# A change to a kernel

A Trainium2 kernel in raw Bass. Each change is traced through the code before it is run; then its result is given, and at the end why.

## The inputs

The reference program's inputs, by name, type and shape:

~~~text
x: float32 [6250, 256]
src: int32 [100000]
dst: int32 [100000]
L0_gnn_W: float32 [512, 256]
L0_gnn_b: float32 [256]
L0_mix_t: float32 [4]
L0_mix_w_qkv: float32 [256, 384]
L0_mix_mem_kv: float32 [2, 4, 32, 4]
L0_mix_w_out: float32 [128, 256]
L0_mix_b_out: float32 [256]
L0_mix_g_out: float32 [256]
L0_mix_g_pre: float32 [256]
L0_ffn_Wr: float32 [256, 8]
L0_ffn_br: float32 [8]
L0_ffn_ln_g: float32 [8, 256]
L0_ffn_ln_b: float32 [8, 256]
L0_ffn_W1: float32 [8, 256, 1024]
L0_ffn_b1: float32 [8, 1024]
L0_ffn_W2: float32 [8, 1024, 256]
L0_ffn_b2: float32 [8, 256]
~~~

## The kernel

This version passes the check below. Parts that the changes do not touch are left out, as marked.

~~~python
from contextlib import ExitStack
import concourse.bass as bass
from concourse import mybir
F32 = mybir.dt.float32
BF16 = mybir.dt.bfloat16
F32R = mybir.dt.float32r
I32 = mybir.dt.int32
U32 = mybir.dt.uint32
ALU = mybir.AluOpType
ACT = mybir.ActivationFunctionType
AX = mybir.AxisListType.X
ds = bass.ds
P = 128
N = 6250
D = 256
DC = D // P
NT = (N + P - 1) // P
# ... lines 18 to 20 left out
EFULL, EREST = EDGES // P, EDGES % P
EJ, EP = 7, EROWS // 7
NOWHERE = 1 << 20
STEPS_J = 7
STEP_BLOCK = 8
S_GROUP = 4
BLOCKS = (EFULL + 1 + (NT - 1) + STEP_BLOCK - 1) // STEP_BLOCK
# ... lines 28 to 32 left out
ACCW = D + 2
HEADS, HD = 4, 32
HID = HEADS * HD
MEM = 4
SPLITS = 4
KVW = 2 * HID + 2
EXPERTS, HIDDEN = 8, 1024
HC = HIDDEN // P
MT = 2 * P
# ... lines 42 to 54 left out
    def after(self, ins):
        self.count = self.count + 1
        ins.then_inc(self.sem, 1)
        self.eng.wait_ge(self.sem, self.count)
def until(eng, sem, value):
    if isinstance(value, int) and value <= 0:
        return
    eng.wait_ge(sem, value)
def stand_alone(eng, passed):
    eng.sem_inc(passed, 1)
def repeat(eng, links, body, first, end):
    start = links.count if links else 0
    body(first)
    if end - first <= 1:
        return
    per = (links.count - start) if links else 0
    with eng.Fori(first + 1, end) as i:
        if links:
            links.count = start + (i - first) * per if per else start
# ... lines 74 to 79 stand in the diff
def build_program(nc, x, src, dst, gnn_W, gnn_b, w_qkv, mem_kv, w_out, b_out, g_out, g_pre,
                  Wr, br, ln_g, ln_b, W1, b1, W2, b2, out):
    ctx = ExitStack()
    with ctx:
# ... lines 84 to 91 left out
        def dram(name, shape, dt=F32):
            return nc.dram_tensor(name, shape, dt, kind="Internal").ap()
# ... lines 94 to 96 left out
        s_d = dram("s_d", (NT, P, D))
# ... lines 98 to 108 left out
        def lend(stage, n):
            at = taken[stage]
            taken[stage] += n
            if stage != "a":
                assert at + n <= EXPERTS * HC * D - LATE
                return w2s[:, LATE + at:LATE + at + n]
            if at + n <= LATE:
                return w2s[:, at:at + n]
            at = max(at, LATE)
            taken[stage] = at + n
            at += NT * KVW - LATE
            assert at + n <= EXPERTS * DC * HIDDEN
            return w1s[:, at:at + n]
# ... lines 122 to 133 left out
        w_outs = lend("a", D)
# ... lines 135 to 145 left out
        ek = zs_flat[:, 0:8 * HID].rearrange("p (t d) -> p t d", t=8)
        kmax, kmaxb, kmaxrow, ctxs, ctxT = (xn_flat[:, k * HID:(k + 1) * HID] for k in range(5))
# ... lines 148 to 151 left out
        G = sb("G", [P, STEP_BLOCK, ACCW])
        S, S_r = shared("S", [P, 2, S_GROUP, P])
        S_flat = S[:, :, :, :].rearrange("p a b n -> p (a b n)")
        GW = STEP_BLOCK * ACCW
        G_half = [G, ring[:, 0:GW].rearrange("p (k w) -> p k w", w=ACCW)]
        S_half = [S, ring[:, GW:GW + 2 * S_GROUP * P].rearrange("p (a b n) -> p a b n", a=2, b=S_GROUP)]
# ... lines 158 to 171 left out
        ident = sb("ident", [P, P])
        iota = sb("iota", [P, P])
        before = sb("before", [P, P], BF16)
# ... lines 175 to 177 left out
        r16 = sb("r16", [P, NT])
# ... lines 179 to 183 left out
        cnt = sb("cnt", [P, EXPERTS], BF16)
        used = [0]
        def tiny(n):
# ... lines 187 to 193 stand in the diff
        u_s = lend("b", D)
        bacc = lend("b", HIDDEN)
        bres = lend("b", D)
        b2s = lend("b", D)
        w_qu = lend("b", DC * (HID + D)).rearrange("p (c n) -> p c n", c=DC)
        bg_bc, bo_bc, go_bc, M2, sB = (lend("b", D) for _ in range(5))
        drow_flat = lend("b", P * STEPS_J)[0:1, :]
        acc_at = drow_flat.bitcast(I32)
        cmpb = lend("b", 14 * 32).bitcast(BF16).rearrange("p (j d) -> p j d", j=14)
        sqj = lend("b", D)
        bsplit = lend("b", D // 2).bitcast(BF16)
# ... lines 205 to 208 left out
        ub_low, ub_a, ub_b, ub_acc = ub(w2s[:, 0:2 * RT * D]), ub(lend("c", 2 * RT * D)), ub(lend("c", 2 * RT * D)), ub(acc_flat)
# ... lines 210 to 221 left out
        xe = [inacc(2 * PAYW).rearrange("p (j w) -> p j w", w=PAYW) for _ in range(2)]
        xhi, xlo = ([inacc(DC * MT, acc_r_flat) for _ in range(2)] for _ in range(2))
        w1hi, w1lo = (inacc(DC * HIDDEN, acc_r_flat).rearrange("p (k n) -> p k n", n=HIDDEN) for _ in range(2))
        w1_end = moe_at[0]
        hhi, hlo = (inacc(HC * MT, acc_r_flat) for _ in range(2))
        b1c = [inacc(HC) for _ in range(2)]
        wid = [inacc(4).rearrange("p (j k) -> p j k", k=2) for _ in range(2)]
        nid = [inacc(2).bitcast(I32) for _ in range(2)]
# ... lines 230 to 264 left out
        qm = tiny2(HEADS)
        qsum = tiny2(HEADS)
        rq = tiny2(HEADS)
# ... lines 268 to 281 left out
        rn, nrm, ss6, ratio, nbias, dl, e2, w1, w2 = (tiny3(RT) for _ in range(9))
        ve, sd, rsd = (tiny3(RT, 2) for _ in range(3))
        st6, lg, mx, ix = tiny3(RT, 6), tiny3(RT, 8), tiny3(RT, 8), tiny3(RT, 8)
        mv, ixf, posf = tiny3(RT, 2), tiny3(RT, 2), tiny3(RT, 2)
        posi = [tiny3(RT, 2).bitcast(I32) for _ in range(2)]
# ... lines 287 to 293 left out
        bank = [ctx.enter_context(nc.psum_tensor(f"bank{i}", [P, 512], F32)) for i in range(8)]
        names = """consts_pool consts_dve weights_in neigh_in dve_links act_links sort_links edges_written edges_in
# ... lines 296 to 298 left out
            s_built p_ready acc_done waits_passed
            xa_in kv_mm kv_act kv_dve kmaxT km_ready kmaxrowT kmaxrow_ready mk_exp ek_sub ek_exp ctx_mm
            ctx_ready ctxT_mm ctxT_ready M2_mm M2_ready
            xb_in sb_in qu_mm qu_evac q_sub q_exp q_ready qT_mm qT_sb o_mm o_evac o_nrm bu_ready bu_out u_out
            w1_in w2raw_in w2_split w2_out bf_mm bf_evac fold_done b1_mm late_free w2_in
# ... lines 304 to 308 left out
        pair = {n: [sem(f"{n}{h}") for h in range(2)] for n in (
            "x_in", "var_ready", "ln_sd", "xn_ready", "s_ready", "xnT_mm", "xnT_ready", "z_mm", "z_ready", "z_out", "xnT_out", "s_out",
            "u_in", "b_in", "x1_out", "scattered",
# ... lines 312 to 317 stand in the diff
        W1_FREE = [g for g in range(GROUPS) if GROUP_AT[g] * PAYW < w1_end][-1]
        def part(it, half):
            return 2 * it + half if it else 1
# ... lines 321 to 323 left out
        s_t = s_d.rearrange("t p d -> p t d")
        bu_t = bu_d.rearrange("t p d -> p t d")
        out_t = out.rearrange("(t p) d -> p t d", p=P)
        def moe_tiles(eng, links, body):
            def two(turn):
                body(2 * turn, 0)
                body(2 * turn + 1, 1)
# ... lines 331 to 342 left out
        def load_w2(eng, first, end, done):
            for e in range(first, end):
                eng.dma_start(w2s_r[:, e * HC * D:(e + 1) * HC * D].bitcast(F32R), w2hi_d[e]).then_inc(done, 16)
        def split(eng, links, hi, lo, v):
            links.after(eng.tensor_copy(hi.bitcast(F32R), v))
            return eng.tensor_tensor(lo.bitcast(F32R), v, hi, ALU.subtract)
        SPLIT_AT = EXPERTS + 1
        SPLIT_END = SPLIT_AT + EXPERTS * SPLITS
        block = ctx.enter_context(nc.Block())
        @block.sync
        def _(sp):
            def load_x(i):
                for h in range(2):
                    until(sp, pair["x_in"][h], 16 * i)
# ... lines 357 to 373 left out
            def stores(i, first=False):
                store_unit(i, 0, 6 * i, 3)
                if not first:
# ... lines 377 to 387 left out
            def load_a(t):
                until(sp, s["kv_mm"], t)
# ... lines 390 to 392 left out
            sp.wait_ge(s["kv_mm"], NT)
            sp.dma_start(xTs[:, :], xnT_d[0]).then_inc(s["xb_in"], 16)
            sp.dma_start(sB[:, :], s_d[0]).then_inc(s["sb_in"], 16)
            def store_b(t):
                sp.wait_ge(s["bu_ready"], t + 1)
                sp.dma_start(bu_d[ds(t, 1), :, 0:D].rearrange("o p d -> (o p) d"), b_s).then_inc(s["bu_out"], 16)
            def io_b(t, first=False, last=False):
                if not last:
                    sp.wait_ge(s["qu_mm"], t + 1)
                    sp.dma_start(xTs[:, :], xnT_d[ds(t + 1, 1)].rearrange("o p d -> (o p) d")).then_inc(s["xb_in"], 16)
                sp.wait_ge(s["qu_evac"], t + 1)
                sp.dma_start(bu_d[ds(t, 1), :, D:2 * D].rearrange("o p d -> (o p) d"), u_s).then_inc(s["u_out"], 16)
                if not first:
                    store_b(t - 1)
                    sp.dma_start(sB[:, :], s_d[ds(t, 1)].rearrange("o p d -> (o p) d")).then_inc(s["sb_in"], 16)
            def io_load(t, to, frm):
                io_b(t)
                sp.dma_start(to, frm).then_inc(s["w1_in"], 16)
            def w1_of(e):
                return (w1s[:, ds(e * (DC * HIDDEN), DC * HIDDEN)].rearrange("p (c n) -> p c n", c=DC),
                        W1[ds(e, 1)].rearrange("o (c p) n -> p (o c) n", p=P))
            def store_split(e, q, n):
                sp.wait_ge(s["w2_split"], n + 1)
                for to, frm in ((w2hi_d, w2hi), (w2lo_d, w2lo)):
                    sp.dma_start(to[ds(e, 1), :, q * QW:(q + 1) * QW].rearrange("o p n -> (o p) n"), frm).then_inc(s["w2_out"], 16)
            def io_split(t, q):
                io_b(t)
                n = t - SPLIT_AT
                e = n - q * EXPERTS
                if e > 0:
                    store_split(e - 1, q, n - 1)
                elif q > 0:
                    store_split(EXPERTS - 1, q - 1, n - 1)
                sp.dma_start(w2raw.rearrange("p (c n) -> p c n", n=D),
                             w2_parts[ds(e, 1), q].rearrange("o p c n -> p (o c) n")).then_inc(s["w2raw_in"], 16)
            io_b(0, first=True)
            sp.wait_ge(s["M2_ready"], 1)
            for t in range(1, SPLIT_AT):
                io_load(t, *w1_of(t - 1))
            for t in range(SPLIT_AT, SPLIT_END):
                io_split(t, (t - SPLIT_AT) // EXPERTS)
            io_b(SPLIT_END)
# ... lines 435 to 440 left out
                sp.dma_start(b, bu_t[:, t0:t0 + nt, 0:D]).then_inc(pair["b_in"][g % 2], 16)
            load_ub(0)
            load_ub(1)
            for t in range(SPLIT_END + 1, NT - 1):
                io_b(t)
            io_b(NT - 1, last=True)
            store_b(NT - 1)
            sp.wait_ge(s["u_out"], 16 * NT)
            sp.wait_ge(s["bu_out"], 16 * NT)
            load_ub(2)
            load_ub(3)
            for g in range(GROUPS):
# ... lines 453 to 475 left out
            def load_xe(t, h, turn):
                r = sp.value_load(moetab[0:1, ds(t, 1)], min_val=0, max_val=PADROW)
                until(sp, s["xe_free"], t - 1)
                sp.dma_start(xe[h], bucket_d[ds(r, MT), :].rearrange("(j p) w -> p j w", p=P)).then_inc(pair["xe_in"][h], 16)
            def load_xes(turn):
                for h in range(2):
                    load_xe(2 * turn + h, h, turn)
# ... lines 483 to 485 left out
        def _(pool):
            def iota_f(ap, pattern, base, mult):
                return pool.iota(ap, pattern=pattern, base=base, channel_multiplier=mult, allow_small_or_imprecise_dtypes=True)
# ... lines 489 to 498 left out
            def add_unit(i, h, t0, nt):
                pool.wait_ge(pair["xn_ready"][h], i + 1)
                until(pool, pair["s_out"][h], 16 * i)
                pool.tensor_tensor(ss[h][:, 0:nt, :], x_all[:, ds(t0, nt), :], xn[h][:, 0:nt, :], ALU.add).then_inc(pair["s_ready"][h], 1)
# ... lines 503 to 536 left out
            for step in range(STEP_BLOCK * BLOCKS):
                half, k = step // STEP_BLOCK % 2, step % STEP_BLOCK
# ... lines 539 to 541 left out
                pool.indirect_dma_start(out=G_half[half][:, k, 0:D], out_offset=None, in_=z_d[:, :],
                                        in_offset=bass.IndirectOffsetOnAxis(ap=srcT[:, step:step + 1], axis=0)
                                        ).then_inc(g_in[half][k // S_GROUP], 16)
# ... lines 545 to 572 left out
            def add_y(t, par, j):
# ... lines 574 to 576 left out
                pool.indirect_dma_start(out=out[:, :], out_offset=bass.IndirectOffsetOnAxis(ap=nid[par][:, j:j + 1], axis=0),
                                        in_=ys[par][:, j, :], in_offset=None, compute_op=ALU.add).then_inc(s["y_add"], 16)
# ... lines 579 to 591 left out
        def _(act):
# ... lines 593 to 630 left out
            for to, frm in ((w_qu[:, :, HID:HID + D], gnn_W[0:D, :].rearrange("(c p) n -> p c n", p=P)),
# ... lines 632 to 642 left out
                act.dma_start(to, frm).then_inc(s["weights_in"], 16)
                n_w += 1
            with nc.allow_non_contiguous_dma(reason="small parameters, transposed once"):
# ... lines 646 to 651 left out
                act.dma_start(mv1[:, 0:HID], mem_kv[1].rearrange("h d m -> m (h d)")).then_inc(s["weights_in"], 16)
            assert n_w + 3 * DC + 2 == N_WEIGHTS
            act.wait_ge(s["unsorted_ready"], 2)
            with act.If(act.value_load(flag[0:1, 0:1], min_val=0, max_val=1) > 0):
                act.dma_start(kept_d, edges_d).then_inc(s["edges_kept"], 16)
                act.wait_ge(s["edges_kept"], 16)
                def feed(row):
                    until(act, s["row_out"], 32 * row)
# ... lines 660 to 670 left out
            act.activation(r16[:, :], t49, ACT.Sqrt).then_inc(s["sd_ready"], 1)
            def kv(t):
                act.wait_ge(s["kv_mm"], t + 1)
                act.activation(kv_all[:, ds(t, 1), 0:2 * HID].rearrange("p o w -> p (o w)"), bank[4][:, 0:2 * HID], ACT.Copy,
                               scale=r16[:, ds(t, 1)]).then_inc(s["kv_act"], 1)
# ... lines 676 to 679 left out
            act.activation(mkT[:, :], mkT[:, :], ACT.Exp).then_inc(s["mk_exp"], 1)
            def exp_k(g, nt=8, rows=P):
                act.wait_ge(s["ek_sub"], g + 1)
                act.activation(ek[0:rows, 0:nt, :], ek[0:rows, 0:nt, :], ACT.Exp).then_inc(s["ek_exp"], 1)
            for g in range(6):
                exp_k(g)
# ... lines 686 to 692 stand in the diff
                act.activation(nrmB, ssB, ACT.Sqrt).then_inc(s["o_nrm"], 1)
            def copy_qT(t):
                act.wait_ge(s["qT_mm"], t + 1)
# ... lines 696 to 716 stand in the diff
                    act.wait_ge(s["y_ready"], part(g, first // 3))
                    y = acc[:, t0 + first:t0 + min(first + 3, nt), 0:D]
                    a = act.activation(y, y, ACT.Relu)
# ... lines 720 to 737 left out
            def r_xT(g):
                nt = GROUP_LEN[g]
                until(act, s["lg_mm"], g)
                for half in range((nt + 2) // 3):
                    act.wait_ge(s["xT_mm"], part(g, half))
                    left = min(nt - 3 * half, 3)
                    if left > 2:
                        act.activation(xT6[:, 3 * half + 2, :], bank[2 * half + 1][:, 0:D], ACT.Copy)
                    n = min(left, 2)
                    act.activation(xT6[:, 3 * half:3 * half + n, :], bank[2 * half][:, 0:n * D].rearrange("p (t d) -> p t d", d=D),
                                   ACT.Copy).then_inc(s["xT_ready"], 1)
            def r_e2(g):
                nt = GROUP_LEN[g]
                act.wait_ge(s["pick_ready"], g + 1)
                act.activation(e2[:, 0:nt], dl[:, 0:nt], ACT.Exp).then_inc(s["e2_ready"], 1)
# ... lines 753 to 795 left out
        def _(dve):
# ... lines 797 to 812 left out
            dve.tensor_scalar(ident[:, :], iota[:, :], pcol, None, ALU.is_equal).then_inc(s["consts_dve"], 1)
# ... lines 814 to 817 left out
            def stats(i, h, t0, nt):
# ... lines 819 to 828 left out
                dve.tensor_scalar(mean_rstd[:, 1, ds(t0, nt)], mv6[:, 0:nt, 1], EPS_LN, None, ALU.add).then_inc(pair["var_ready"][h], 1)
# ... lines 830 to 874 left out
            def sort_edges():
# ... lines 876 to 894 left out
                def sort_row(row):
# ... lines 896 to 909 left out
                    dve.tensor_scalar(at_i[:, 1:2], pos_f, float(P), None, ALU.add).then_inc(s["row_pos"], 1)
# ... lines 911 to 917 left out
            def tables():
# ... lines 919 to 939 left out
                dve.tensor_scalar(d128, dcol, float(P), None, ALU.mult).then_inc(s["ecol_ready"], 1)
# ... lines 941 to 949 left out
            dve.tensor_scalar(go_bc[:, :], go_bc[:, :], float(D) ** 0.5, None, ALU.mult).then_inc(s["consts_dve"], 1)
# ... lines 951 to 957 left out
            for j in range(STEPS_J):
                a = dve.tensor_scalar(steps_f[:, j, 1, :], steps_e[:, j, 1, :], d128[:, j:j + 1], None, ALU.subtract)
            a.then_inc(s["stepsf_ready"], 1)
            z_unit(UN - 1, 1, 3)
            for k, tab in ((0, srcT), (1, dstT)):
                to = tab[:, :].rearrange("e (p j) -> e j p", j=STEPS_J)
                for half, (j0, j1) in enumerate(((0, 4), (4, 7))):
                    dve.wait_ge(s["stepT_ready"], 2 * k + half + 1)
                    a = dve.tensor_copy(to[:, j0:j1, :], bank[2 * k + half][:, 0:(j1 - j0) * P].rearrange("e (j p) -> e j p", p=P))
# ... lines 967 to 969 left out
            L.after(dve.tensor_tensor(t49, var49, rstd, ALU.mult))
            L.after(dve.tensor_tensor(t49, t49, rstd, ALU.mult))
            dve.tensor_scalar(t49, t49, float(D), None, ALU.mult).then_inc(s["rstd_ready"], 1)
            dve.wait_ge(s["sd_ready"], 1)
            L.after(dve.tensor_scalar(r16[:, :], r16[:, :], TINY, None, ALU.max))
            L.after(dve.reciprocal(r16[:, :], r16[:, :]))
            dve.tensor_scalar(r16[:, :], r16[:, :], float(D) ** 0.5, None, ALU.mult).then_inc(s["rstd_ready"], 1)
# ... lines 977 to 982 left out
            dve.memset(G_half[1][:, :, D:ACCW], 1.0)
            dve.memset(kmax, -3e38)
            dve.memset(kv_all[:, :, 2 * HID:KVW], 1.0).then_inc(s["consts_dve"], 1)
            dve.wait_ge(s["drow_in"], 16)
            L.after(dve.tensor_scalar(acc_at, drow_flat, float(PAYW), None, ALU.mult))
            def build_S(group, half, slot):
                dve.tensor_tensor(S_half[half][:, slot, :, :], iota[:, :].rearrange("p (o n) -> p o n", o=1).to_broadcast([P, S_GROUP, P]),
                                  dstT[:, ds(S_GROUP * group, S_GROUP)].rearrange("p (g o) -> p g o", o=1).to_broadcast([P, S_GROUP, P]),
                                  ALU.is_equal).then_inc(s["s_built"], 1)
            def walk(i, half, hooks={}):
                _, places = nc.values_load_multi_w_load_instructions(
                    acc_at[0:1, ds(STEP_BLOCK * i, STEP_BLOCK)], engines=[mybir.EngineType.DVE], min_val=0, max_val=NT * PAYW,
                    skip_runtime_bounds_check_because="a count of at most NT tiles, times the width of one")
                for k in range(STEP_BLOCK):
                    step = STEP_BLOCK * i + k
                    if k % S_GROUP == 0:
                        until(dve, s["p_ready"], step - S_GROUP)
                        build_S(2 * i + k // S_GROUP + 2, 1 - half, k // S_GROUP)
# ... lines 1001 to 1007 stand in the diff
            build_S(1, 0, 1)
            L.after(dve.tensor_copy(bres[0:EXPERTS, :], b2s[0:EXPERTS, :]))
            for k in range(3):
                to = brows[32 * k:32 * k + EXPERTS, :]
                L.after(dve.tensor_copy(brows[0:EXPERTS, :] if k == 0 else bsplit[0:EXPERTS, :], bres[0:EXPERTS, :]))
                part_k = brows[0:EXPERTS, :] if k == 0 else bsplit[0:EXPERTS, :]
                if k:
                    dve.tensor_copy(to, part_k)
                if k < 2:
                    L.after(dve.tensor_tensor(bres[0:EXPERTS, :], bres[0:EXPERTS, :], part_k, ALU.subtract))
            dve.wait_ge(s["consts_pool"], 2)
            dve.tensor_copy(acc[:, 0:NT, ID_AT:ID_AT + 1].rearrange("p t o -> p (t o)"), idcol)
            def kmax_tile(t, rows=P):
                dve.wait_ge(s["kv_act"], t + 1)
# ... lines 1022 to 1028 stand in the diff
            L.after(dve.tensor_reduce(km2, kmem, AX, ALU.max))
            L.after(dve.tensor_tensor(km1, km1, km2, ALU.max))
            dve.tensor_copy(kmaxb, km1.to_broadcast([P, HID])).then_inc(s["km_ready"], 1)
            dve.wait_ge(s["kmaxrowT"], 1)
            L.after(dve.tensor_copy(kmaxrow, bank[6][:, 0:P]))
            dve.tensor_tensor(mkT[:, :], mkT[:, :], kmaxrow[0:MEM], ALU.subtract).then_inc(s["kmaxrow_ready"], 1)
            def sub_k(g, nt=8, rows=P):
                until(dve, s["ctx_mm"], g + 0)
                dve.wait_ge(s["kv_act"], NT)
                dve.tensor_tensor(ek[0:rows, 0:nt, :], kv_all[0:rows, ds(8 * g, nt), 0:HID],
                                  kmaxrow[0:rows].rearrange("p (o d) -> p o d", o=1).to_broadcast([rows, nt, HID]),
                                  ALU.subtract).then_inc(s["ek_sub"], 1)
            A2 = NT - 1
            blocks(lambda i, h, turn: walk(i, h, {0: lambda: sub_k(i - A2)}), A2, A2 + 6)
            sub_k(6, 1, TAIL)
            dve.wait_ge(s["ctx_mm"], 7)
            L.after(dve.reciprocal(rS, bank[5][:, HID:HID + 1]))
            dve.scalar_tensor_tensor(out=ctxs, in0=bank[5][:, 0:HID], scalar=rS, in1=headmask,
                                     op0=ALU.mult, op1=ALU.mult).then_inc(s["ctx_ready"], 1)
# ... lines 1048 to 1069 stand in the diff
            def b_o2(t):
                dve.wait_ge(s["o_nrm"], t + 1)
                dve.wait_ge(s["sb_in"], 16 * (t + 1))
                until(dve, s["bu_out"], 16 * t)
                L.after(dve.tensor_scalar(rnB, nrmB, TINY, None, ALU.max))
                L.after(dve.reciprocal(rnB, rnB))
# ... lines 1076 to 1086 stand in the diff
                c = bacc[0:EXPERTS, n * 512:(n + 1) * 512]
                dve.scalar_tensor_tensor(out=c, in0=bank[5][0:EXPERTS, :], scalar=ident[0:EXPERTS, ds(e, 1)],
                                         in1=c, op0=ALU.mult, op1=ALU.add).then_inc(s["bf_evac"], 1)
            def with_split(hooks):
                def more(t):
                    n = t - SPLIT_AT - 1
                    def split_w2():
# ... lines 1094 to 1117 stand in the diff
            L.after(dve.reciprocal(rdeg[:, :], rdeg[:, :]))
            def r_y(g):
                t0, nt = GROUP_AT[g], GROUP_LEN[g]
                dve.wait_ge(pair["u_in"][g % 2], 16 * (g // 2 + 1))
                for tt in range(nt):
                    y = acc[:, t0 + tt, 0:D]
                    a = dve.scalar_tensor_tensor(out=y, in0=y, scalar=rdeg[:, t0 + tt:t0 + tt + 1], in1=ub_of[g][0][:, tt, :],
                                                 op0=ALU.mult, op1=ALU.add)
                    if tt % 3 == 2 or tt == nt - 1:
                        a.then_inc(s["y_ready"], 1)
            def r_x1(g):
# ... lines 1129 to 1133 left out
                for tt in range(nt):
                    x1 = acc[:, t0 + tt, 0:D]
                    a = dve.scalar_tensor_tensor(out=x1, in0=x1, scalar=rn[:, tt:tt + 1], in1=ub_of[g][1][:, tt, :],
                                                 op0=ALU.mult, op1=ALU.add)
# ... lines 1138 to 1146 left out
                dve.tensor_scalar(ve[:, 0:nt, 0:1], mv[:, 0:nt, 1:2], EPS_LN, None, ALU.add)
                dve.tensor_scalar(ve[:, 0:nt, 1:2], mv[:, 0:nt, 1:2], 1.0 + EPS_LN, EPS_LN * EPS_LN, ALU.mult, ALU.add
                                  ).then_inc(s["ve_ready"], 1)
            def r_scale(g):
# ... lines 1151 to 1153 left out
                dve.tensor_tensor(ratio[:, 0:nt].rearrange("p (t o) -> p t o", o=1), sd[:, 0:nt, 1:2], rsd[:, 0:nt, 0:1], ALU.mult)
                dve.scalar_tensor_tensor(out=nbias[:, 0:nt].rearrange("p (t o) -> p t o", o=1), in0=mv[:, 0:nt, 0:1], scalar=-1.0,
                                         in1=rsd[:, 0:nt, 1:2], op0=ALU.mult, op1=ALU.mult).then_inc(s["scale_ready"], 1)
            def r_pick(g):
                nt, tail = GROUP_LEN[g], g == GROUPS - 1
                dve.wait_ge(s["lg_mm"], g + 1)
                L.after(dve.tensor_tensor(lg[:, 0:nt, :], bank[6][:, 0:nt * EXPERTS].rearrange("p (t e) -> p t e", e=EXPERTS),
                                          ratio[:, 0:nt].rearrange("p (t o) -> p t o", o=1).to_broadcast([P, nt, EXPERTS]), ALU.mult))
                L.after(dve.tensor_tensor(lg[:, 0:nt, :], lg[:, 0:nt, :],
                                          br_bc.rearrange("p (o e) -> p o e", o=1).to_broadcast([P, nt, EXPERTS]), ALU.add))
# ... lines 1164 to 1175 left out
                if tail:
                    L.after(dve.memset(picked[:, nt - 1, :], 0.0))
                    L.after(dve.tensor_tensor(picked[0:TAIL, nt - 1, :], oh1[0:TAIL, nt - 1, :], oh2[0:TAIL, nt - 1, :], ALU.add))
                n = nt - 1 if tail else nt
                L.after(dve.tensor_tensor(picked[:, 0:n, :], oh1[:, 0:n, :], oh2[:, 0:n, :], ALU.add))
                dve.tensor_tensor(dl[:, 0:nt], mx[:, 0:nt, 1], mx[:, 0:nt, 0], ALU.subtract).then_inc(s["pick_ready"], 1)
            def r_place(g):
# ... lines 1183 to 1185 left out
                dve.tensor_reduce(dcnt[:, :], picked[:, 0:nt, :].rearrange("p t e -> p e t"), AX, ALU.add)
                dve.wait_ge(s["rank_mm"], g + 1)
                L.after(dve.tensor_tensor(rk[:, 0:nt, :], bank[5][:, 0:nt * EXPERTS].rearrange("p (t e) -> p t e", e=EXPERTS),
                                          eoff.rearrange("p (o e) -> p o e", o=1).to_broadcast([P, nt, EXPERTS]), ALU.add))
                dve.tensor_tensor(wv[:, 0:nt, :], rk[:, 0:nt, :], oh1[:, 0:nt, :], ALU.mult)
                L.after(dve.tensor_tensor(pp[:, 0:nt, :], rk[:, 0:nt, :], oh2[:, 0:nt, :], ALU.mult))
                dve.tensor_reduce(posf[:, 0:nt, 0], wv[:, 0:nt, :], AX, ALU.add)
                L.after(dve.tensor_reduce(posf[:, 0:nt, 1], pp[:, 0:nt, :], AX, ALU.add))
                dve.tensor_copy(posi[g % 2][:, 0:nt, :], posf[:, 0:nt, :])
                dve.tensor_tensor(cnt[:, :], cnt[:, :], dcnt[:, :], ALU.add)
                dve.wait_ge(s["e2_ready"], g + 1)
                L.after(dve.tensor_scalar(w1[:, 0:nt], e2[:, 0:nt], 1.0, None, ALU.add))
                L.after(dve.reciprocal(w1[:, 0:nt], w1[:, 0:nt]))
                L.after(dve.tensor_tensor(w2[:, 0:nt], e2[:, 0:nt], w1[:, 0:nt], ALU.mult))
                def per_row(v):
                    return v[:, 0:nt].rearrange("p (t o) -> p t o", o=1).to_broadcast([P, nt, EXPERTS])
                dve.tensor_tensor(wv[:, 0:nt, :], oh1[:, 0:nt, :], per_row(w1), ALU.mult)
                L.after(dve.tensor_tensor(wt[:, 0:nt, :], oh2[:, 0:nt, :], per_row(w2), ALU.mult))
                dve.tensor_tensor(acc[:, t0:t0 + nt, W_AT:W_AT + EXPERTS], wv[:, 0:nt, :], wt[:, 0:nt, :], ALU.add).then_inc(s["pay_ready"], 1)
# ... lines 1205 to 1210 stand in the diff
            r_x1(0)
            r_scale(0)
            for g in range(1, GROUPS):
# ... lines 1214 to 1226 left out
            dve.tensor_tensor(padpos_i, padpos, cf, ALU.add)
            L.after(dve.tensor_scalar(ci, cf, float(MT - 1), None, ALU.add))
            L.after(dve.tensor_scalar(ci, ci, 8, None, ALU.logical_shift_right))
            L.after(dve.tensor_copy(ntf, ci))
            L.after(dve.tensor_tensor_scan(ce, ones49[:, 0:EXPERTS], ntf, 0.0, ALU.mult, ALU.add))
            L.after(dve.tensor_scalar(dl8, ntf, -float(MT), float(CAP), ALU.mult, ALU.add))
            L.after(dve.scalar_tensor_tensor(out=j8, in0=ce, scalar=pcol, in1=dl8, op0=ALU.is_le, op1=ALU.mult, accum_out=rc))
            L.after(dve.scalar_tensor_tensor(out=j8, in0=ce, scalar=pcol, in1=ones49[:, 0:EXPERTS], op0=ALU.is_le, op1=ALU.mult, accum_out=ec))
            L.after(dve.scalar_tensor_tensor(out=rc, in0=pcol, scalar=float(MT), in1=rc, op0=ALU.mult, op1=ALU.add))
# ... lines 1236 to 1247 left out
            def first_weights(t, q, e):
                dve.wait_ge(s["w1hi_ready"], MOE_PARTS * t + q + 1)
                cols = slice(q * PART, (q + 1) * PART)
                dve.tensor_tensor(w1lo[:, :, cols].bitcast(F32R), w1_part(e, q), w1hi[:, :, cols], ALU.subtract).then_inc(s["w1_ready"], 1)
            def turned(t, par, e):
# ... lines 1253 to 1256 left out
                dve.tensor_tensor(xlo[par].bitcast(F32R), bank[4][:, :], xhi[par], ALU.subtract).then_inc(s["xs_ready"], 1)
# ... lines 1258 to 1268 left out
            def moe(i, par):
# ... lines 1270 to 1279 left out
                for q in range(MOE_PARTS):
                    if in_range(i, 2):
                        first_weights(i + 2, q, e)
                    if in_range(i, 1):
                        dve.wait_ge(s["h_hi"], MOE_PARTS * (i + 1) + q + 1)
                        cols = slice(q * 2 * MT, (q + 1) * 2 * MT)
                        dve.tensor_tensor(hlo[:, cols].bitcast(F32R), raw[q % 2], hhi[:, cols], ALU.subtract).then_inc(s["h_split"], 1)
# ... lines 1287 to 1295 left out
        def _(pe):
# ... lines 1297 to 1346 left out
            for k in range(2):
                for half, (j0, j1) in enumerate(((0, 4), (4, 7))):
                    for j in range(j0, j1):
                        m = pe.transpose(bank[2 * k + half][:, (j - j0) * P:(j - j0 + 1) * P], steps_f[:, j, k, :], ident[:, :])
# ... lines 1351 to 1354 left out
            def follow(spare=7):
                pe.matmul(bank[spare][:, 0:P], before[:, :], ones_b[:, :], start=True, stop=True)
            def walk(i, half, turn, hooks={}):
                if -1 in hooks:
                    hooks[-1]()
                for k in range(STEP_BLOCK):
                    step = STEP_BLOCK * i + k
# ... lines 1362 to 1375 stand in the diff
                for c in range(DC):
                    m = pe.matmul(bank[4][:, 0:2 * HID], xTs[:, c * P:(c + 1) * P], w_kv[:, c, :], start=(c == 0), stop=(c == DC - 1))
                m.then_inc(s["kv_mm"], 1)
            pe.wait_ge(s["consts_dve"], 4)
# ... lines 1380 to 1390 stand in the diff
                pe.wait_ge(s["ek_exp"], g + 1)
                if g == 0:
                    pe.wait_ge(s["kv_act"], NT)
                for j in range(nt):
                    m = pe.matmul(bank[5][:, 0:HID + 2], ek[0:rows, j, :],
                                  kv_all[0:rows, ds(8 * g + j, 1), HID:KVW].rearrange("p o w -> p (o w)"),
                                  start=False, stop=last, skip_group_check=True)
                m.then_inc(s["ctx_mm"], 1)
# ... lines 1399 to 1411 stand in the diff
                until(pe, s["qu_evac"], t)
                for c in range(DC):
                    m = pe.matmul(bank[4][:, 0:HID + D], xTs[:, c * P:(c + 1) * P], w_qu[:, c, :], start=(c == 0), stop=(c == DC - 1))
# ... lines 1415 to 1421 stand in the diff
                pe.matmul(bank[6][:, P:P + D], qT_s, M2[:, :], start=True, stop=True).then_inc(s["o_mm"], 1)
            def bfold(e, n):
                until(pe, s["bf_evac"], 2 * e + n)
                for c in range(DC):
                    m = pe.matmul(bank[5][0:EXPERTS, :], lnb[:, c, :], w1s[:, ds((e * DC + c) * HIDDEN + n * 512, 512)],
                                  start=(c == 0), stop=(c == DC - 1))
# ... lines 1428 to 1451 stand in the diff
                t0, nt = GROUP_AT[g], GROUP_LEN[g]
                for half in range((nt + 2) // 3):
                    pe.wait_ge(s["pay_x"], part(g, half))
                    for tt in range(3 * half, min(3 * half + 3, nt)):
                        at = (tt - 3 * half) % 2 * D
                        for c in range(DC):
                            m = pe.transpose(bank[2 * half + (tt - 3 * half) // 2][:, at + c * P:at + (c + 1) * P],
                                             acc[:, t0 + tt, c * P:(c + 1) * P], ident[:, :])
                    m.then_inc(s["xT_mm"], 1)
                    follow()
            def r_logits(g):
                nt = GROUP_LEN[g]
                for half in range((nt + 2) // 3):
                    pe.wait_ge(s["xT_ready"], part(g, half))
                    for tt in range(3 * half, min(3 * half + 3, nt)):
# ... lines 1467 to 1470 left out
                follow()
            def r_rank(g):
                pe.wait_ge(s["pick_ready"], g + 1)
                for tt in range(GROUP_LEN[g]):
                    to = bank[5][:, tt * EXPERTS:(tt + 1) * EXPERTS]
                    pe.matmul(to, before[:, :], picked[:, tt, :], start=True, stop=False)
                    for b in range(tt):
                        pe.matmul(to, ones_b[:, :], picked[:, b, :], start=False, stop=False)
                    m = pe.matmul(to, ones_b[:, :], cnt[:, :], start=False, stop=True)
                m.then_inc(s["rank_mm"], 1)
                follow()
# ... lines 1482 to 1491 left out
            def turn_x(t, par, turn):
                pe.wait_ge(pair["xe_in"][par], 16 * (turn + 1))
                until(pe, s["xs_ready"], t)
# ... lines 1495 to 1498 left out
            def layer1(t, par, q):
# ... lines 1500 to 1504 left out
                for half in range(2):
                    c = 2 * q + half
                    to = bank[q][:, half * MT:(half + 1) * MT]
# ... lines 1508 to 1514 left out
            def layer2(t, par, q, e):
                n = MOE_PARTS * t + q
                to = [bank[6 + par][:, j * D:(j + 1) * D] for j in range(2)]
# ... lines 1518 to 1563 left out
def kernel(**inputs):
# ... lines 1565 to 1570 left out
    for name in _INS:
        a = _np.ascontiguousarray(inputs[name])
        arrays[f"in_{name}_dram"] = a
        args.append(nc.dram_tensor(f"in_{name}_dram", a.shape, _mybir.dt.from_np(a.dtype), kind="ExternalInput").ap())
# ... lines 1575 to 1578 left out
~~~

## The check

Each version is built for the chip and then run in the instruction-level simulator with its race detector on. The run must end, and the outputs must be finite and agree with the reference within bounds. A version can fail by a data race, a semaphore race, a deadlock, NaN or inf, wrong values, a read of memory that it has not written, or a refusal by the build. The simulator fills memory that was never written with NaN and refuses most reads of bytes that still belong to an earlier tile.

## Change 1, to the kernel above

~~~diff
--- before.py
+++ after.py
@@ -74,6 +74,15 @@
         body(i)
     if links:
         links.count = start + (end - first) * per
+def banks_of_walk(steps, early_end):
+    early, late = (0, 1, 2, 3, 6, 7), (0, 1, 2, 3, 7)
+    used, places = {}, []
+    for step in range(steps):
+        order = early if step < early_end else late
+        b = min(order, key=lambda k: used.get(k, -1))
+        places.append((b, used.get(b, -1) + 1))
+        used[b] = step
+    return places
 def blocks(body, first, end):
     for i in range(first, end):
         body(i, i % 2, i // 2)
@@ -187,7 +196,7 @@
             used[0] += n
             assert used[0] <= 200
             return small[:, used[0] - n:used[0]]
-        q_s = lend("b", HID)
+        q_s = [lend("b", HID) for _ in range(2)]
         qT_s = lend("b", HID)
         o_s = lend("b", D)
         b_s = lend("b", D)
@@ -312,6 +321,7 @@
             "xe_in", "w2l_in")}
         g_in = [[sem(f"g_in{h}{k}") for k in range(STEP_BLOCK // S_GROUP)] for h in range(2)]
         UN = 8
+        WALK = banks_of_walk(STEP_BLOCK * BLOCKS, STEP_BLOCK * (NT - 1))
         def scattered_by(g):
             return 32 * sum(GROUP_LEN[g % 2:g + 1:2])
         SCATTERED = [scattered_by(GROUPS - 1 - (GROUPS - 1 - h) % 2) for h in range(2)]
@@ -686,7 +696,7 @@
             exp_k(6, 1, TAIL)
             def exp_q(t):
                 act.wait_ge(s["q_sub"], t + 1)
-                act.activation(q_s, q_s, ACT.Exp).then_inc(s["q_exp"], 1)
+                act.activation(q_s[t % 2], q_s[t % 2], ACT.Exp).then_inc(s["q_exp"], 1)
             def norm_o(t):
                 act.wait_ge(s["o_evac"], t + 1)
                 L.after(act.activation(sqj, o_s, ACT.Square, accum_out=ssB))
@@ -696,21 +706,21 @@
                 until(act, s["o_mm"], t)
                 act.activation(qT_s, bank[6][:, 0:P], ACT.Copy).then_inc(s["qT_sb"], 1)
             def mix(t):
-                exp_q(t)
-                norm_o(t - 1)
-                copy_qT(t)
+                if t >= 2:
+                    norm_o(t - 2)
+                if 0 < t <= NT:
+                    copy_qT(t - 1)
+                if t < NT:
+                    exp_q(t)
             def mix_and_fold(t):
                 mix(t)
-                j = t - 24
-                if t == 24:
+                j = t - 32
+                if j == 0:
                     act.wait_ge(s["bf_mm"], 2 * EXPERTS)
                 w = w1s[:, ds(j * HIDDEN, HIDDEN)]
                 act.activation(w, w, ACT.Copy, scale=lng[:, ds(j, 1)]).then_inc(s["fold_done"], 1)
-            exp_q(0)
-            copy_qT(0)
-            for t in range(1, NT):
-                (mix_and_fold if 24 <= t < 40 else mix)(t)
-            norm_o(NT - 1)
+            for t in range(NT + 2):
+                (mix_and_fold if 32 <= t < 48 else mix)(t)
             def r_relu(g):
                 t0, nt = GROUP_AT[g], GROUP_LEN[g]
                 for first in range(0, nt, 3):
@@ -1001,7 +1011,7 @@
                     dve.wait_ge(s["p_ready"], step + 1)
                     until(dve, s["acc_done"], step)
                     to = acc_flat[:, ds(places[k], ACCW)]
-                    dve.tensor_tensor(to, to, bank[k % 4][:, 0:ACCW], ALU.add).then_inc(s["acc_done"], 1)
+                    dve.tensor_tensor(to, to, bank[WALK[step][0]][:, 0:ACCW], ALU.add).then_inc(s["acc_done"], 1)
                     if k in hooks:
                         hooks[k]()
             build_S(0, 0, 0)
@@ -1022,7 +1032,8 @@
                 until(dve, s["kv_dve"], t)
                 dve.tensor_tensor(kmax[0:rows], kv_all[0:rows, ds(t, 1), 0:HID].rearrange("p o w -> p (o w)"), kmax[0:rows],
                                   ALU.max).then_inc(s["kv_dve"], 1)
-            blocks(lambda i, h, turn: walk(i, h, {7: lambda: kmax_tile(i)}), 0, NT - 1)
+            blocks(lambda i, h, turn: walk(i, h, {3: lambda: kmax_tile(i - 1)} if i else {}), 0, NT - 1)
+            kmax_tile(NT - 2)
             kmax_tile(NT - 1, TAIL)
             dve.wait_ge(s["kmaxT"], 1)
             dve.tensor_reduce(km1, bank[6][:, 0:P], AX, ALU.max)
@@ -1048,22 +1059,25 @@
             dve.wait_ge(s["ctxT_mm"], 1)
             dve.tensor_copy(ctxT, bank[6][:, 0:P]).then_inc(s["ctxT_ready"], 1)
             dve.wait_ge(s["M2_mm"], 1)
-            dve.tensor_copy(M2[:, :], bank[7][:, 0:D]).then_inc(s["M2_ready"], 1)
-            q4 = q_s.rearrange("p (h d) -> p h d", h=HEADS)
+            dve.tensor_copy(M2[:, :], bank[4][:, 0:D]).then_inc(s["M2_ready"], 1)
+            q4 = [v.rearrange("p (h d) -> p h d", h=HEADS) for v in q_s]
             def heads(v):
                 return v.rearrange("p (h o) -> p h o", o=1).to_broadcast([P, HEADS, HD])
             def b_q1(t):
+                q = q4[t % 2]
                 dve.wait_ge(s["qu_mm"], t + 1)
-                L.after(dve.tensor_scalar(q_s, bank[4][:, 0:HID], r16[:, ds(t, 1)], None, ALU.mult))
-                L.after(dve.tensor_reduce(qm, q4, AX, ALU.max))
-                dve.tensor_tensor(q4, q4, heads(qm), ALU.subtract).then_inc(s["q_sub"], 1)
+                until(dve, s["qT_mm"], t - 1)
+                L.after(dve.tensor_scalar(q_s[t % 2], bank[4][:, 0:HID], r16[:, ds(t, 1)], None, ALU.mult))
+                L.after(dve.tensor_reduce(qm, q, AX, ALU.max))
+                dve.tensor_tensor(q, q, heads(qm), ALU.subtract).then_inc(s["q_sub"], 1)
                 until(dve, s["u_out"], 16 * t)
                 dve.tensor_tensor(u_s, bank[4][:, HID:HID + D], bg_bc[:, :], ALU.add).then_inc(s["qu_evac"], 1)
             def b_q2(t):
+                q = q4[t % 2]
                 dve.wait_ge(s["q_exp"], t + 1)
-                L.after(dve.tensor_reduce(qsum, q4, AX, ALU.add))
+                L.after(dve.tensor_reduce(qsum, q, AX, ALU.add))
                 L.after(dve.reciprocal(rq, qsum))
-                dve.tensor_tensor(q4, q4, heads(rq), ALU.mult).then_inc(s["q_ready"], 1)
+                dve.tensor_tensor(q, q, heads(rq), ALU.mult).then_inc(s["q_ready"], 1)
             def b_o1(t):
                 dve.wait_ge(s["o_mm"], t + 1)
                 dve.tensor_tensor(o_s, bank[6][:, P:P + D], bo_bc[:, :], ALU.add).then_inc(s["o_evac"], 1)
@@ -1076,11 +1090,14 @@
                 L.after(dve.scalar_tensor_tensor(out=o_s, in0=o_s, scalar=rnB, in1=go_bc[:, :], op0=ALU.mult, op1=ALU.mult))
                 dve.tensor_tensor(b_s, o_s, sB[:, :], ALU.add).then_inc(s["bu_ready"], 1)
             B0 = A2 + 6
-            def b_hooks(t, first=False):
-                hk = {0: lambda: b_q1(t), 3: lambda: b_q2(t)}
-                if not first:
-                    hk[1] = lambda: b_o1(t - 1)
-                    hk[6] = lambda: b_o2(t - 1)
+            def b_hooks(t):
+                hk = {}
+                if t < NT:
+                    hk[3] = lambda: b_q1(t)
+                    hk[6] = lambda: b_q2(t)
+                if t >= 2:
+                    hk[0] = lambda: b_o1(t - 2)
+                    hk[5] = lambda: b_o2(t - 2)
                 return hk
             def b_fold(e, n):
                 dve.wait_ge(s["bf_mm"], 2 * e + n + 1)
@@ -1094,24 +1111,20 @@
                         dve.wait_ge(s["w2raw_in"], 16 * (n + 1))
                         until(dve, s["w2_out"], 32 * n)
                         split(dve, L, w2hi, w2lo, w2raw).then_inc(s["w2_split"], 1)
-                    return {**hooks(t), 5: split_w2}
+                    return {**hooks(t), 1: split_w2}
                 return more
             def fold_hooks(t):
-                hk = b_hooks(t)
-                e = t - 16
-                hk[4] = lambda: (until(dve, s["bf_evac"], 2 * e), b_fold(e, 0))
-                hk[7] = lambda: b_fold(e, 1)
-                return hk
-            walk(B0, B0 % 2, b_hooks(0, True))
-            for first, end, hooks in ((1, SPLIT_AT + 1, b_hooks), (SPLIT_AT + 1, 16, with_split(b_hooks)), (16, 24, with_split(fold_hooks)),
-                                      (24, SPLIT_END + 1, with_split(b_hooks)), (SPLIT_END + 1, NT, b_hooks)):
+                n = t - 16
+                return {**b_hooks(t), 4: lambda: (until(dve, s["bf_evac"], n), b_fold(n // 2, n % 2))}
+            for first, end, hooks in ((0, SPLIT_AT + 1, b_hooks), (SPLIT_AT + 1, 16, with_split(b_hooks)), (16, 32, with_split(fold_hooks)),
+                                      (32, SPLIT_END + 1, with_split(b_hooks)), (SPLIT_END + 1, NT + 1, b_hooks)):
                 blocks(lambda i, h, turn: walk(i, h, hooks(i - B0)), B0 + first, B0 + end)
-                if end == 24:
+                if end == 32:
                     dve.wait_ge(s["b1_mm"], 1)
                     dve.tensor_copy(b1T[:, :].rearrange("p (e c) -> p c e", c=HC),
                                     bank[5][:, 0:HC * EXPERTS].rearrange("p (c e) -> p c e", e=EXPERTS))
-            walk(B0 + NT, (B0 + NT) % 2, {1: lambda: b_o1(NT - 1), 6: lambda: b_o2(NT - 1)})
             blocks(lambda i, h, turn: walk(i, h), B0 + NT + 1, BLOCKS)
+            b_o1(NT - 1)
             dve.wait_ge(s["acc_done"], STEP_BLOCK * BLOCKS)
             deg = acc[:, 0:NT, D:D + 1].rearrange("p t o -> p (t o)")
             L.after(dve.tensor_scalar(rdeg[:, :], deg, 1.0, None, ALU.max))
@@ -1205,6 +1218,7 @@
                 dve.wait_ge(s["pay_ready"], g + 1)
             r_y(0)
             r_y(1)
+            b_o2(NT - 1)
             dve.memset(picked[:, :, :], 0.0)
             L.after(dve.memset(padrow, 0.0))
             dve.tensor_scalar(padrow[:, ID_AT:ID_AT + 1], pcol, float(NT * P), None, ALU.add).then_inc(s["late_free"], 1)
@@ -1362,14 +1376,11 @@
                     if k % S_GROUP == 0:
                         pe.wait_ge(g_in[half][k // S_GROUP], 16 * S_GROUP * (turn + 1))
                         pe.wait_ge(s["s_built"], 2 * i + k // S_GROUP + 1)
-                    until(pe, s["acc_done"], step - 3)
-                    pe.matmul(bank[k % 4][:, 0:ACCW], S_half[half][:, k // S_GROUP, k % S_GROUP, :], G_half[half][:, k, :], start=True, stop=True).then_inc(s["p_ready"], 1)
-                    if k in (3, 5, 7):
-                        follow()
+                    to, free = WALK[step]
+                    until(pe, s["acc_done"], free)
+                    pe.matmul(bank[to][:, 0:ACCW], S_half[half][:, k // S_GROUP, k % S_GROUP, :], G_half[half][:, k, :], start=True, stop=True).then_inc(s["p_ready"], 1)
                     if k in hooks:
                         hooks[k]()
-                        if k in (3, 7):
-                            follow()
             def kv(t):
                 pe.wait_ge(s["xa_in"], 16 * (t + 1))
                 until(pe, s["kv_act"], t)
@@ -1380,11 +1391,10 @@
             blocks(lambda i, h, turn: walk(i, h, turn, {6: lambda: kv(i)}), 0, NT - 1)
             kv(NT - 1)
             pe.wait_ge(s["kv_dve"], NT)
+            pe.wait_ge(s["acc_done"], STEP_BLOCK * (NT - 1))
             pe.transpose(bank[6][:, 0:P], kmax, ident[:, :]).then_inc(s["kmaxT"], 1)
-            follow()
             pe.wait_ge(s["km_ready"], 1)
             pe.transpose(bank[6][:, 0:P], kmaxb, ident[:, :]).then_inc(s["kmaxrowT"], 1)
-            follow()
             pe.wait_ge(s["mk_exp"], 1)
             pe.matmul(bank[5][:, 0:HID + 2], mkT[:, :], mv1[:, :], start=True, stop=False, skip_group_check=True)
             def ctx_mm(g, nt=8, rows=P, last=False):
@@ -1399,13 +1409,10 @@
             A2 = NT - 1
             blocks(lambda i, h, turn: walk(i, h, turn, {7: lambda: ctx_mm(i - A2)}), A2, A2 + 6)
             ctx_mm(6, 1, TAIL, True)
-            follow()
             pe.wait_ge(s["ctx_ready"], 1)
             pe.transpose(bank[6][:, 0:P], ctxs, ident[:, :]).then_inc(s["ctxT_mm"], 1)
-            follow()
             pe.wait_ge(s["ctxT_ready"], 1)
-            pe.matmul(bank[7][:, 0:D], ctxT, w_outs, start=True, stop=True).then_inc(s["M2_mm"], 1)
-            follow(4)
+            pe.matmul(bank[4][:, 0:D], ctxT, w_outs, start=True, stop=True).then_inc(s["M2_mm"], 1)
             pe.wait_ge(s["M2_ready"], 1)
             def qu(t):
                 pe.wait_ge(s["xb_in"], 16 * (t + 1))
@@ -1415,7 +1422,7 @@
                 m.then_inc(s["qu_mm"], 1)
             def turn_q(t):
                 pe.wait_ge(s["q_ready"], t + 1)
-                pe.transpose(bank[6][:, 0:P], q_s, ident[:, :]).then_inc(s["qT_mm"], 1)
+                pe.transpose(bank[6][:, 0:P], q_s[t % 2], ident[:, :]).then_inc(s["qT_mm"], 1)
             def mix_out(t):
                 pe.wait_ge(s["qT_sb"], t + 1)
                 until(pe, s["o_evac"], t)
@@ -1428,24 +1435,25 @@
                 m.then_inc(s["bf_mm"], 1)
             B0 = A2 + 6
             def b_hooks(t):
-                return {-1: lambda: qu(t), 5: lambda: turn_q(t), 7: lambda: mix_out(t)}
+                hk = {}
+                if t < NT:
+                    hk[-1] = lambda: qu(t)
+                if t:
+                    hk[3] = lambda: turn_q(t - 1)
+                    hk[5] = lambda: mix_out(t - 1)
+                return hk
             def fold_hooks(t):
-                hk = b_hooks(t)
-                e = t - 16
-                hk[3] = lambda: bfold(e, 0)
-                hk[6] = lambda: bfold(e, 1)
-                return hk
+                n = t - 16
+                return {**b_hooks(t), 1: lambda: bfold(n // 2, n % 2)}
             blocks(lambda i, h, turn: walk(i, h, turn, b_hooks(i - B0)), B0, B0 + 16)
             pe.wait_ge(s["w1_in"], 16 * EXPERTS)
-            blocks(lambda i, h, turn: walk(i, h, turn, fold_hooks(i - B0)), B0 + 16, B0 + 24)
+            blocks(lambda i, h, turn: walk(i, h, turn, fold_hooks(i - B0)), B0 + 16, B0 + 32)
             pe.wait_ge(s["bf_evac"], 2 * EXPERTS)
             for c in range(HC):
                 m = pe.matmul(bank[5][:, c * EXPERTS:(c + 1) * EXPERTS], bacc[0:EXPERTS, c * P:(c + 1) * P], ident[0:EXPERTS, 0:EXPERTS],
                               start=True, stop=True)
             m.then_inc(s["b1_mm"], 1)
-            follow()
-            blocks(lambda i, h, turn: walk(i, h, turn, b_hooks(i - B0)), B0 + 24, B0 + NT)
-            walk(B0 + NT, (B0 + NT) % 2, (B0 + NT) // 2)
+            blocks(lambda i, h, turn: walk(i, h, turn, b_hooks(i - B0)), B0 + 32, B0 + NT + 1)
             blocks(lambda i, h, turn: walk(i, h, turn), B0 + NT + 1, BLOCKS)
             pe.wait_ge(s["acc_done"], STEP_BLOCK * BLOCKS)
             def r_turn(g):
~~~

### Trace

1. The diff, hunk by hunk.
- `banks_of_walk`: table of (bank, `acc_done` threshold) per step.
- `q_s`: two buffers of HID columns in stage "b", 128 more columns.
- `WALK`: six banks for steps below 8*48 = 384, then five (0, 1, 2, 3, 7).
- ACT: `exp_q` by parity; `mix(t)` runs `norm_o(t-2)`, `copy_qT(t-1)`, `exp_q(t)`; the fold moves to t = 32..47.
- DVE walk: bank from `WALK`; `kmax_tile(i - 1)` at hook 3.
- DVE: M2 read from bank 4; `b_q1` gains a `qT_mm` wait.
- DVE hooks: `b_o1(t-2)` at 0, `b_q1(t)` at 3, `b_o2(t-2)` at 5, `b_q2(t)` at 6.
- DVE: `split_w2` goes from hook 5 to hook 1; one `b_fold` per walk at 4; the last `b_o1` and `b_o2` are moved out.
- PE: `follow` calls removed; thresholds from `WALK`; bank 6 waits for `acc_done`; M2 into bank 4; `turn_q(t-1)` at 3, `mix_out(t-1)` at 5; `bfold` once per walk at 1.

2. `WALK` by hand. Steps 0..5 take banks 0, 1, 2, 3, 6, 7 with threshold 0; step 6 takes bank 0 with threshold 1. Steps 378..383 take 0, 1, 2, 3, 6, 7. Step 384 takes bank 0 (threshold 379), 387 takes bank 3 (382), 388 takes bank 7 (384), 389 takes bank 0 (385). After that the period is 5. DVE increments `acc_done` once per step and reads the same table, so each reuse follows its evacuation. `blocks` is a Python loop, so `WALK[step]` has an integer index. Who held banks 6 and 7 before step 4 is in left-out lines, but the gathers wait on z data through `g_in`. This closes on the printed lines.

3. Does the kmax stage close? PE issues `kv(i)` at hook 6 of walk i, and DVE's `kmax_tile(i-1)` at hook 3 of walk i waits for `kv_act` of i, which `kv(i-1)` produces. The two trailing calls cover tiles 47 and 48. Before writing bank 6, PE does `pe.wait_ge(s["acc_done"], STEP_BLOCK * (NT - 1))`, that is 384, which DVE reaches before it waits for `kmaxT`. Closed.

4. M2 in bank 4: the earlier reader is ACT's `kv`, and `ctx_mm` at g == 0 waits `kv_act` >= NT. `qu(0)` is behind `pe.wait_ge(s["M2_ready"], 1)`. Closed.

5. `q_s` by parity: `b_q1(t)` overwrites the buffer of t-2, and `until(dve, s["qT_mm"], t - 1)` waits for `turn_q(t-2)`, issued in PE walk t-1 at k = 3. That in turn needs `q_ready` = t-1 from `b_q2(t-2)` in DVE walk t-2. No cycle; closed.

6. Bank 6 in the mixed stage. In walk t, PE at k = 3 runs `turn_q(t-1)`, which writes `bank[6][:, 0:P]` after `pe.wait_ge(s["q_ready"], t + 1)` with argument t-1: count t, from DVE walk t-1 at k = 6. DVE reads `bank[6][:, P:P + D]` in `b_o1(t-2)` at k = 0 of walk t, later than that. Is there another order? In the period-5 stretch, step 8i+3 waits `acc_done` >= 8i-1, which precedes that hook. `mix_out(t-1)` waits `o_evac` >= t-1, but comes at k = 5. So for t = 2, `turn_q(1)` and `b_o1(0)` are not ordered by printed waits. The columns differ (0..127 against 128..383), so no bytes are shared. The Trainium skill's PSUM page says two engines in one bank and quadrant at once collide even at disjoint columns. This is a possible bank conflict that depends on timing and on how the check treats disjoint columns. On the ACT side, `norm_o(t-2)` waits `o_evac` >= t-1 before `copy_qT(t-1)`, so that read is ordered.

7. SP against the delayed `b_o2`. `io_b(t)` waits `qu_mm` t+1, loads xTs, waits `qu_evac` t+1, stores u, then `store_b(t - 1)` with `sp.wait_ge(s["bu_ready"], t + 1)`, which is count t here. The last of those t increments comes from `b_o2(t-1)`, now in DVE walk t+1 at k = 5. Does plain `io_b` close a cycle? DVE walk t+1 needs before k = 5: `qu_mm` t+2, whose xTs load was issued in `io_b(t)` before `store_b`; `u_out` 16*(t+1), also issued before `store_b`; and `sb_in` 16*t and `bu_out` 16*(t-1), both from `io_b(t-1)`. No cycle for plain tiles.

8. Now the split tiles. `SPLIT_AT` = 8+1 = 9. SP runs `io_split(9, 0)`, whose first line is `io_b(t)`, and only afterwards issues the `w2raw_in` load for n = 0. `io_b(9)` contains `store_b(8)`, waiting `bu_ready` >= 9, that is `b_o2(0)` to `b_o2(8)`.
The DVE table applies `with_split(b_hooks)` from t = 10. There n = 10-9-1 = 0, and `split_w2` at hook 1 does `dve.wait_ge(s["w2raw_in"], 16 * (n + 1))`, needing 16. `b_hooks(10)` has `b_o2(t - 2)`, that is `b_o2(8)`, at hook 5 of the same walk.

9. Can anything break that circle? After walk 9, DVE has run `b_o2(0)` to `b_o2(7)`, so `bu_ready` is 8. DVE in walk 10 stops at k = 1 for `w2raw_in` = 16. SP stops in `io_b(9)` for `bu_ready` = 9. The printed increment of `w2raw_in` is the DMA behind that SP wait, and the printed increment of `bu_ready` is the `b_o2` behind that DVE wait. Each engine takes its own stream in order. `{**hooks(t), 1: split_w2}` does not replace hook 5. In the old table `b_o2(8)` ran in walk 9 at k = 6, before the split of walk 10, so this circle was open.

10. The remaining places. `bfold` n = 0..15 falls in walks 16..31 with matching `bf_evac` counts. The bias copy at `end == 32` waits `b1_mm`, which PE issues after walk 31; ACT's fold starts at 32 behind `bf_mm` = 16. The late `b_o2(48)` follows `r_y(0)` and `r_y(1)`, whose loads SP issues before `store_b(48)`, and it precedes the `late_free` increment. These close on the printed lines, though execution does not reach those after walk 10.

11. Weighing. The wait circle of steps 8 and 9 is met on every schedule: DVE walk B0+10, k = 1, against SP's `store_b(8)`. The bank 6 ordering of step 6 comes earlier in the program but touches disjoint columns and depends on timing, so it ranks second. The forecast is that the run stops with DVE waiting on `w2raw_in` and SP on `bu_ready`.

Verdict before the run: it deadlocks (chance of passing: 3 in 100).

### Result

The version failed with a data race.

~~~text
PsumBankConflict: PSUM bank conflict (core 0): DVE READ(bank6) and the earlier PE WRITE(bank6) both use PSUM bank 6, partitions 0-31, and nothing orders them: the earlier instruction is PE instruction #838 and engine DVE is only synchronized with PE instructions through #834.
Prior Instruction I-19690 :  PE Matmult wait:S[q_ready]>=2 out=[dt.float32@bank6_set:[[512, 128], [1, 128]]] in=[dt.float32@ident_set:[[128, 128], [1, 128]], dt.float32@w2s_lent_set+8320:[[16384, 128], [1, 128]]] start_tensor_calc=True stop_tensor_calc=True is_transpose=True tile_size=(128, 128) tile_position=(0, 0)  update:S[qT_mm]++1
Current Instruction I-11466 : DVE TensorTensor wait:S[o_mm]>=1 out=[dt.float32@w2s_lent_set+8576:[[16384, 128], [1, 256]]] in=[dt.float32@bank6_set+128:[[512, 128], [1, 256]], dt.float32@w2s_lent_set+11904:[[16384, 128], [1, 256]]] op=AluOpType.add  update:S[o_evac]++1
~~~

## Trying a fix

Step 6 found it: PE #838 is `turn_q(1)`, waiting only `q_ready` >= 2; the DVE read of columns 128..383, waiting `o_mm` >= 1, is `b_o1(0)`. `turn_q` needs the `o_evac` wait. Steps 8 and 9 hold too: `split_w2` must follow `b_o2`.

~~~diff
--- before.py
+++ after.py
@@ -1112,5 +1112,5 @@
                         until(dve, s["w2_out"], 32 * n)
                         split(dve, L, w2hi, w2lo, w2raw).then_inc(s["w2_split"], 1)
-                    return {**hooks(t), 1: split_w2}
+                    return {**hooks(t), 7: split_w2}
                 return more
             def fold_hooks(t):
@@ -1423,4 +1423,5 @@
             def turn_q(t):
                 pe.wait_ge(s["q_ready"], t + 1)
+                until(pe, s["o_evac"], t)
                 pe.transpose(bank[6][:, 0:P], q_s[t % 2], ident[:, :]).then_inc(s["qT_mm"], 1)
             def mix_out(t):
~~~

`turn_q(t-1)` at k = 3 now waits for `b_o1(t-2)`, which DVE runs at hook 0 of the same walk on a product from the previous walk, so no cycle appears. Hook 7 is free and follows hook 5, so `b_o2(8)` releases `store_b(8)` before `split_w2` waits for `w2raw_in`. The remaining risk is the late `b_o2(NT - 1)`: its small buffers may share space with later ones in left-out lines. Chance of passing: 82 in 100.

The patched version passed the check.

The run confirms that both hunks together pass the check; the patched version was not run on a chip. The wait in `turn_q` cures the fault: that transpose now starts only after `b_o1` has read the bank. The move to hook 7 drops the change's hook 1 for `split_w2`; neither hunk was tested alone, so the need for this move rests on steps 8 and 9 and not on a run. The aliasing worry was a guess at left-out lines.

## Why change 1 failed

The deciding rule is the message's, and the Trainium skill's PSUM page gives its ground: two engines in one bank and quadrant at once collide, so a semaphore must order their accesses. Before the change, `b_q2(t)` ran at hook 3, after `b_o1(t - 1)` at hook 1, so `q_ready` also told PE that the bank read was over. On a chip the read would be at risk if the accesses overlap in time; that was not run.

The trace in hindsight. Step 6 found the exact pair and then discounted it; step 11 ranked it second because it "touches disjoint columns and depends on timing". That discount was wrong: the PSUM page that step 6 cites covers disjoint columns, and a race detector judges missing order, not overlap in one run. Since no wait orders the pair, the report was certain, and it falls in walk 2, well before walk 10. Step 11's forecast, a stop with DVE on `w2raw_in` and SP on `bu_ready`, was therefore wrong for this run.

Steps 8 and 9 hold on the printed lines. No run showed that deadlock, because the race came first. The patched version does not have it: `split_w2` at hook 7 comes after `b_o2(8)` at hook 5, so `store_b(8)` can go ahead and SP can issue the load that DVE then waits for.

To carry over. When a software pipeline is shifted by a walk, recheck each PSUM bank shared by two engines for orderings that a semaphore gave only through its old place in a queue. An unordered pair of accesses by two engines in one bank and quadrant counts as a fault at disjoint columns too, and of two faults the run reports the one that it meets first.
